# A change to a kernel

A Trainium2 kernel in raw Bass. Each change is traced through the code before it is run; then its result is given, and at the end why.

## The inputs

The reference program's inputs, by name, type and shape:

~~~text
L0_attn_resid: float32 [4, 1024, 256]
L0_attn_norm_w: float32 [256]
L0_attn_skip_w: float32 [512, 256]
L0_attn_in_w: float32 [512, 256]
L0_attn_conv_w: float32 [512, 4]
L0_attn_conv_b: float32 [512]
L0_attn_wd1: float32 [128, 512]
L0_attn_wd2: float32 [512, 128]
L0_attn_wd2_b: float32 [512]
L0_attn_wB: float32 [16, 512]
L0_attn_wC: float32 [16, 512]
L0_attn_A_log: float32 [512, 16]
L0_attn_W_D: float32 [512]
L0_attn_out_w: float32 [256, 512]
L0_ffn_Wr: float32 [256, 8]
L0_ffn_W1: float32 [8, 256, 512]
L0_ffn_V1: float32 [8, 256, 512]
L0_ffn_W2: float32 [8, 512, 256]
~~~

## The kernel

This version passes the check below. Parts that the changes do not touch are left out, as marked.

~~~python
import concourse.bass as bass
from concourse import mybir
from contextlib import ExitStack
F32 = mybir.dt.float32
I32 = mybir.dt.int32
ALU = mybir.AluOpType
ACT = mybir.ActivationFunctionType
AX = mybir.AxisListType
P = 128
BATCH, SEQ, D = 4, 1024, 256
E, N, R, TAPS = 512, 16, 128, 4
EXPERTS, FF, TOPK = 8, 512, 2
EPS = 1e-5
TOKENS = BATCH * SEQ
KD, KE = D // P, E // P
CH = 256
SUB = CH // P
CHUNKS = TOKENS // CH
# ... lines 19 to 25 stand in the diff
WE = KD * FF
assert WE == (FF // P) * D
F_PLACES = [1, 4, 6, 8, 10, 11, 13, 14, 16, 17, 20, 21, 22, 23, 24, 25, 26, 28]
B_PLACES = [(5, ("B1",)), (7, ("B2", 0)), (7, ("CV", 0)), (9, ("B2", 1)), (9, ("CV", 1)), (10, ("X2", 0)),
            (12, ("CV", 2)), (14, ("CV", 3)), (15, ("X2", 1)), (18, ("B3",)), (19, ("B4",)), (20, ("SP",)),
# ... lines 31 to 37 stand in the diff
def pieces(c):
    at = [[] for _ in range(2 * N)]
    if c >= 1:
        for k, piece in O_PLACES:
            at[k].append(piece + (c - 1,) if len(piece) > 1 else (piece[0], 0, c - 1))
    if c + 1 < CHUNKS:
# ... lines 44 to 54 stand in the diff
        at[29].append(("FB", -1))
    elif c < LAST_FFN:
        for k, place in enumerate(F_PLACES):
            at[place].append((("FA", "FB", "FC")[k % 3], TPC * (c - FIRST_FFN) + k // 3))
    elif c == LAST_FFN:
        at[F_PLACES[0]].append(("FA", JT))
        at[F_PLACES[1]].append(("FC", JT))
        for t in range(len(F_PLACES) - 2):
            at[F_PLACES[2 + t]].append(("S", t))
    else:
        first = len(F_PLACES) - 2
        late = [k for k in F_PLACES if k > LAST_O]
        rest = list(range(first, TT - 2))
        for t, k in zip(rest, F_PLACES[:len(rest) - len(late)] + late):
# ... lines 69 to 75 stand in the diff
def ahead(t):
    if t == 0 or t == TT - SUB:
        return [t, t + 1]
    return [] if t + 1 in (TT - SUB, TT) else [t + 1]
def banks_of(piece):
    kind = piece[0]
    if kind == "B2":
        return ["G"] if piece[1] == 0 else ["V"]
    if kind == "O3":
        return ["H"] if piece[1] == 0 else ["V"]
    if kind == "FA":
        return (["H"] if piece[1] < JT else []) + (["G"] if piece[1] > 0 else [])
    if kind == "FB":
        return (["V"] if piece[1] >= 0 else []) + (["X"] if piece[1] + 1 < JT else [])
# ... lines 90 to 96 stand in the diff
    order = list(prologue())
    begins = {}
    uses, count = {}, {"H": 0, "V": 0, "X": 0, "G": 0}
    def walk(piece):
# ... lines 101 to 103 left out
    for piece in order:
# ... lines 105 to 110 left out
    for piece in epilogue():
        walk(piece)
    return uses, begins
def mamba_moe(nc, x, norm_w, skip_wT, in_wT, conv_w, conv_b, wd1T, wd2T, wd2_b, wBCT, A_log, W_D, out_wT,
# ... lines 115 to 117 left out
    with ctx:
        def sb(name, shape, dt=F32):
            return ctx.enter_context(nc.sbuf_tensor(name, shape, dt))
        def sem(name):
            return ctx.enter_context(nc.semaphore(name))
# ... lines 123 to 130 left out
        inw = sb("inw", [P, KD, E])
        skw = sb("skw", [P, KD, E])
        wd1 = sb("wd1", [P, KE, R])
        wd2 = sb("wd2", [P, E])
        wbc = sb("wbc", [P, KE, 2 * N])
        outw = sb("outw", [P, KE, D])
        wrt = sb("wrt", [P, KD, EXPERTS])
        cw = sb("cw", [P, KE, TAPS])
        cb = sb("cb", [P, KE])
        db = sb("db", [P, KE])
        Am = sb("Am", [P, KE, N])
        WD = sb("WD", [P, KE])
        nw = sb("nw", [P, KD])
        idn = sb("idn", [P, P])
        edge = sb("edge", [P, KE, TAPS - 1])
        st6 = sb("st6", [P, 2, 6])
# ... lines 147 to 150 left out
        nmr = sb("nmr", [P, TT])
# ... lines 152 to 159 left out
        xch = sb("xch", [P, 2, SUB, D])
# ... lines 161 to 166 left out
        x2 = sb("x2", [P, 2, KE, CH])
        delta = sb("delta", [P, 2, KE, CH])
        uT = sb("uT", [P, 2, SUB, E])
        yac = sb("yac", [P, 2, SUB, E])
        y1 = sb("y1", [P, KE, CH])
        BC = sb("BC", [P, 2, SUB, 2 * N])
        dtT = sb("dtT", [P, CH])
        carry = sb("carry", [P, N, KE])
        aexp = sb("aexp", [P, 2, KE, CH])
        ub = sb("ub", [P, 2, SUB, E])
        hb = sb("hb", [P, 2, KE, CH])
        tok = sb("tok", [P, 4, D])
        xT = sb("xT", [P, 2, KD, P])
        th = sb("th", [P, FF])
        g1 = sb("g1", [P, FF])
        vs = sb("vs", [P, FF])
        gT = sb("gT", [P, FF])
        mst = sb("mst", [P, 2, D])
        xall = w1[:, :].rearrange("p (t d) -> p t d", t=TT)
        rt = v1[:, :].rearrange("p (k t e) -> p k t e", k=WE * EXPERTS // (TT * EXPERTS), t=TT)
        trim = w2[:, 0:P]
        ones = w2[:, P:2 * P]
        csts = w2[:, 2 * P:2 * P + cst.shape[1]]
# ... lines 190 to 196 stand in the diff
        ld_w = sem("ld_w")
        ld_xch = [sem("ld_xch0"), sem("ld_xch1")]
        zero_set = sem("zero_set")
        zeroed = sem("zeroed")
        wprep = sem("wprep")
        aprep = sem("aprep")
# ... lines 203 to 207 left out
        halo = sem("halo")
# ... lines 209 to 215 left out
        dlt = sem("dlt")
        uu = sem("uu")
        tqo = sem("tqo")
# ... lines 219 to 224 stand in the diff
        s_cc = sem("s_cc")
        s_hT = sem("s_hT")
        s_acc = sem("s_acc")
# ... lines 228 to 234 stand in the diff
        y_out = [sem("y_out0"), sem("y_out1")]
        gat = [sem(f"gat{i}") for i in range(2)]
        ld_s = [sem("ld_s0"), sem("ld_s1")]
# ... lines 238 to 240 left out
        gbuf = [g1[:, :], vs[:, :]]
        sbuf_x = [tok[:, 0, :], tok[:, 1, :]]
        sbuf_m = [tok[:, 2, :], tok[:, 3, :]]
        def at_least(eng, s, value):
            if value > 0:
                eng.wait_ge(s, value)
        def wait_full(eng, b, piece):
            at_least(eng, full[b], USES[b, piece] + 1)
        def wait_free(eng, b, piece):
# ... lines 250 to 256 stand in the diff
                sp.dma_start(xall[:, t:t + 8, :], x_rows[t * P:(t + 8) * P, :].rearrange("(t p) d -> p t d", p=P)).then_inc(ld_x[t // 8], 16)
            def load_chunk(c):
                if c >= 2:
                    wait_full(sp, "G", ("B1", 0, c - 2))
                sp.dma_start(xch[:, c % 2, :, :], x_rows[c * CH:(c + 1) * CH, :].rearrange("(s p) d -> p s d", p=P)).then_inc(ld_xch[c % 2], 16)
            def load_tile(j):
                if j >= 2:
                    wait_full(sp, "X", ("FB", j - 3))
                sp.dma_start(tok[:, j % 2, :], xbuf[j * P:(j + 1) * P, :]).then_inc(ld_xs[j % 2], 16)
            def do(piece):
                kind = piece[0]
                if kind == "B1" and piece[2] + 1 < CHUNKS:
                    load_chunk(piece[2] + 1)
                elif kind == "O3":
                    s, c = piece[1], piece[2]
                    wait_taken(sp, "HV"[s], piece)
                    t = SUB * c + s
                    sp.dma_start(mbuf[t * P:(t + 1) * P, :], mst[:, s, :]).then_inc(m_out[s], 16)
                elif kind == "R" and piece[1] < 8:
                    sp.wait_ge(zero_set, 2)
                    a0, a1 = piece[1] * JT // 8, (piece[1] + 1) * JT // 8
                    sp.dma_start(xbuf.rearrange("(p a) d -> p a d", p=P)[:, a0:a1, :],
                                 gT[:, 0:D].unsqueeze(1).to_broadcast([P, a1 - a0, D])).then_inc(zeroed, 16)
                elif kind == "D" and piece[1] == TT // 2 - 1:
                    sp.wait_ge(xn_r, 2 * TT)
                    sp.dma_start(w1[:, :].rearrange("p (e k f) -> p e k f", e=EXPERTS, k=KD), W1.rearrange("e (k p) f -> p e k f", p=P)).then_inc(ld_w, 16)
                elif kind == "RB":
                    sp.wait_ge(stat, STAT_END)
# ... lines 285 to 292 stand in the diff
                    load_tile(piece[1] + 2)
                elif kind == "FC" and piece[1] > 0:
                    j = piece[1] - 1
                    wait_taken(sp, "X", piece)
                    sp.dma_start(ybuf[j * P:(j + 1) * P, :], tok[:, 2 + j % 2, :]).then_inc(y_out[j % 2], 16)
                elif kind == "S":
                    t = piece[1]
                    if t == 0:
                        for k in range(2):
                            sp.wait_ge(y_out[k], 16 * JT // 2)
                    for tn in ahead(t):
                        i = tn % 2
                        sp.wait_ge(m_out[i], 16 * (tn // 2 + 1))
                        at_least(sp, o_out[i], 16 * (tn // 2))
                        sp.dma_start(sbuf_x[i], x_rows[tn * P:(tn + 1) * P, :]).then_inc(ld_s[i], 16)
# ... lines 308 to 316 stand in the diff
            for c in range(CHUNKS):
                for place in pieces(c):
                    for piece in place:
# ... lines 320 to 322 left out
            for i in range(2):
                sp.wait_ge(o_out[i], 16 * TT // 2)
                sp.wait_ge(m_out[i], 16 * TT // 2)
# ... lines 326 to 351 stand in the diff
                    act.wait_ge(stat, step[g])
# ... lines 353 to 359 stand in the diff
                    act.wait_ge(dlt, c + 1)
                for e in range(KE):
# ... lines 362 to 367 stand in the diff
                    c = piece[2]
                    act.wait_ge(ld_xch[c % 2], 16 * (c // 2 + 1))
                    for s in range(SUB):
                        t = SUB * c + s
                        nc.scalar.activation(xch[:, c % 2, s, :], xch[:, c % 2, s, :], ACT.Identity,
                                             bias=nm2[:, t:t + 1], scale=s2[:, t:t + 1]).then_inc(z_done, 1)
# ... lines 374 to 376 left out
                    for k in range(KD):
                        ins = nc.scalar.activation(rnT[:, c % 2, k, :], bank["G"][:, k * CH:(k + 1) * CH], ACT.Identity,
                                                   scale=nw[:, k:k + 1])
                    ins.then_inc(free["G"], 1)
                elif kind == "B2":
                    q, c = piece[1], piece[2]
                    b = "G" if q == 0 else "V"
# ... lines 384 to 389 stand in the diff
                        nc.scalar.activation(xin[:, :, 0:TAPS - 1], src, ACT.Copy).then_inc(halo, 1)
                    act.wait_ge(halo, c + 1)
                    wait_full(act, b, piece)
                    nc.scalar.activation(xin[:, 2 * q:2 * q + 2, TAPS - 1:], bank[b][:, :].rearrange("p (k t) -> p k t", k=2),
                                         ACT.Copy).then_inc(free[b], 1)
                elif kind == "X2":
                    q, c = piece[1], piece[2]
                    act.wait_ge(conv, KE * c + 2 * q + 2)
                    at_least(act, x2r, 2 * c + q)
                    nc.scalar.activation(tqB[:, :, :], xc[:, 2 * q:2 * q + 2, :], ACT.Tanh, scale=0.5).then_inc(tqb, 1)
# ... lines 400 to 406 stand in the diff
                    nc.scalar.activation(dtT[:, :], bank["G"][:, 0:CH], ACT.Copy)
                    nc.scalar.activation(BC[:, c % 2, :, :], bank["G"][:, CH:CH + SUB * 2 * N].rearrange("p (s n) -> p s n", s=SUB),
                                         ACT.Copy).then_inc(free["G"], 1)
                elif kind == "B4":
                    c = piece[2]
                    if c >= 1:
                        at_least(act, dlt, c)
                    if c >= 2:
                        wait_full(act, "V", ("O3", 1, c - 2))
                        act.wait_ge(uu, c - 1)
                    for q, b in enumerate("HV"):
                        wait_full(act, b, piece)
                        for i in range(2):
                            e = 2 * q + i
                            nc.scalar.activation(y1[:, e, :], bank[b][:, i * CH:(i + 1) * CH], ACT.Abs,
                                                 bias=db[:, e:e + 1]).then_inc(spx, 1)
                            ins = nc.scalar.activation(delta[:, c % 2, e, :], bank[b][:, i * CH:(i + 1) * CH], ACT.Relu,
                                                       bias=db[:, e:e + 1])
                        ins.then_inc(free[b], 1)
                elif kind == "SP":
                    c = piece[2]
                    act.wait_ge(spx, 6 * c + 4)
                    nc.scalar.activation(y1[:, :, :], y1[:, :, :], ACT.Exp, scale=-1.0).then_inc(spx, 1)
                    act.wait_ge(spx, 6 * c + 5)
# ... lines 431 to 437 stand in the diff
                elif kind == "O2":
                    q, c = piece[1], piece[2]
                    wait_full(act, "G", piece)
                    at_least(act, gate, 2 * c + q)
                    nc.scalar.activation(tqO[:, :, :], bank["G"][:, :].rearrange("p (k t) -> p k t", k=2), ACT.Tanh,
                                         scale=0.5).then_inc(tqo, 1)
                elif kind == "O3":
                    s, c = piece[1], piece[2]
                    b = "HV"[s]
                    t = SUB * c + s
                    wait_full(act, b, piece)
                    at_least(act, m_out[s], 16 * c)
                    nc.scalar.activation(mst[:, s, :], bank[b][:, 0:D], ACT.Identity, bias=nmr[:, t:t + 1]).then_inc(free[b], 1)
                elif kind == "R":
# ... lines 452 to 462 stand in the diff
                                                 ACT.Copy).then_inc(free["HV"[k]], 1)
                elif kind == "RA":
                    act.wait_ge(stat, STAT_LOGITS)
# ... lines 466 to 476 stand in the diff
                    if j < JT:
                        wait_full(act, "H", piece)
                        nc.scalar.activation(th[:, :], bank["H"][:, :], ACT.Tanh, scale=0.5).then_inc(s_th, 1)
# ... lines 480 to 484 left out
                elif kind == "FB":
                    j = piece[1]
                    if j + 1 < JT:
# ... lines 488 to 490 left out
                        nc.scalar.activation(xT[:, (j + 1) % 2, :, :], bank["X"][:, 0:D].rearrange("p (k t) -> p k t", k=KD),
                                             ACT.Copy).then_inc(free["X"], 1)
                    if j >= 0:
                        wait_full(act, "V", piece)
                        nc.scalar.activation(vs[:, :], bank["V"][:, :], ACT.Copy).then_inc(free["V"], 1)
                elif kind == "FC" and piece[1] > 0:
# ... lines 497 to 510 stand in the diff
                for n in range(N):
                    if N * c + n + 1 < N * CHUNKS:
                        exps(N * c + n + 1)
                    for piece in at[2 * n] + at[2 * n + 1]:
                        do(piece)
            for piece in epilogue():
                do(piece)
        @block.gpsimd
# ... lines 519 to 537 stand in the diff
                kind = piece[0]
                if kind == "CV" and piece[2] not in DVE_CONV:
                    e, c = piece[1], piece[2]
                    b = "G" if e < 2 else "V"
                    wait_taken(pool, b, ("B2", e // 2, c))
                    if c >= 1:
                        wait_full(pool, "V", ("B5", 0, c - 1))
                    first = 6 * (KE * (c - len([k for k in DVE_CONV if k < c])) + e)
                    def product(dst, w, add):
                        return nc.gpsimd.tensor_scalar(dst, xin[:, e, w:w + CH], cw[:, e, w:w + 1], add,
                                                       ALU.mult, ALU.mult if w else ALU.add)
                    product(xc[:, e, :], 0, cb[:, e:e + 1]).then_inc(cvs, 1)
# ... lines 550 to 558 left out
                    pool.wait_ge(conv, KE * c + e + 1)
                elif kind == "DL":
                    c = piece[2]
                    pool.wait_ge(spx, 6 * c + 6)
                    wait_taken(pool, "V", ("B4", 0, c))
                    nc.gpsimd.tensor_tensor(delta[:, c % 2, :, :], delta[:, c % 2, :, :], y1[:, :, :], ALU.add).then_inc(dlt, 1)
                elif kind == "U":
# ... lines 566 to 568 left out
                    nc.gpsimd.tensor_tensor(xc[:, :, :], delta[:, c % 2, :, :], x2[:, c % 2, :, :], ALU.mult).then_inc(uu, 1)
                elif kind == "O2":
# ... lines 571 to 573 left out
                    nc.gpsimd.tensor_tensor(y1[:, 2 * q:2 * q + 2, :], y1[:, 2 * q:2 * q + 2, :], tqO[:, :, :],
                                            ALU.mult).then_inc(gate, 1)
                elif kind == "D":
                    if piece[1] == 0:
                        pool.wait_ge(zeroed, 16 * 8)
                        pool.wait_ge(stat, STAT_END)
                    for t in (2 * piece[1], 2 * piece[1] + 1):
                        pool.wait_ge(xn_r, TT + t + 1)
# ... lines 582 to 588 stand in the diff
                    wait_taken(pool, "H", ("FA", j))
                    nc.gpsimd.tensor_tensor(vs[:, :], g1[:, :], vs[:, :], ALU.mult).then_inc(s_g, 1)
                elif kind == "S":
                    t = piece[1]
# ... lines 593 to 595 left out
                    for tn in ahead(t):
                        at_least(pool, sums, 3 * (tn - 1))
                        for k, sl in enumerate((sl1, sl2)):
                            nc.gpsimd.indirect_dma_start(
                                out=gbuf[tn % 2][:, k * D:(k + 1) * D], out_offset=None, in_=ybuf,
                                in_offset=bass.IndirectOffsetOnAxis(ap=sl[:, tn:tn + 1], axis=0)).then_inc(gat[tn % 2], 16)
# ... lines 602 to 604 left out
            for c in range(CHUNKS):
                at = pieces(c)
                for n in range(N):
                    u = N * c + n
                    if u + 1 < N * CHUNKS:
                        products(u + 1)
                    for piece in at[2 * n]:
                        do(piece)
                    pool.wait_ge(s_scan, 4 * u + 4)
                    nc.gpsimd.tensor_copy(carry[:, n, :], hb[:, u % 2, :, CH - 1]).then_inc(s_cc, 1)
                    for piece in at[2 * n + 1]:
                        do(piece)
            for piece in epilogue():
# ... lines 618 to 627 stand in the diff
                        for i in range(2):
                            e = 2 * q + i
                            mm = pe.transpose(bps[q][:, i * CH + s * P:i * CH + (s + 1) * P],
                                              ub[:, u % 2, s, e * P:(e + 1) * P], idn[:, :])
                    mm.then_inc(s_bT, 1)
            def turn_states(u):
                pe.wait_ge(s_scan, 4 * u + 4)
                for s in range(SUB):
                    at_least(pe, s_acc, 2 * (u - 1) + s + 1)
                    for e in range(KE):
                        mm = pe.transpose(hps[s][:, e * P:(e + 1) * P], hb[:, u % 2, e, s * P:(s + 1) * P], idn[:, :])
                    mm.then_inc(s_hT, 1)
            def do(piece):
                kind = piece[0]
                if kind == "B1":
                    c = piece[2]
                    wait_free(pe, "G", piece)
                    for s in range(SUB):
                        pe.wait_ge(z_done, SUB * c + s + 1)
                        for k in range(KD):
                            mm = pe.transpose(bank["G"][:, k * CH + s * P:k * CH + (s + 1) * P],
                                              xch[:, c % 2, s, k * P:(k + 1) * P], idn[:, :])
                    mm.then_inc(full["G"], 1)
                elif kind == "B2" or kind == "O2":
                    q, c = piece[1], piece[2]
                    b = "G" if q == 0 or kind == "O2" else "V"
                    w = inw if kind == "B2" else skw
                    wait_free(pe, b, piece)
                    wait_taken(pe, "G", ("B1", 0, c))
# ... lines 657 to 659 left out
                            mm = pe.matmul(bank[b][:, i * CH:(i + 1) * CH], w[:, k, e * P:(e + 1) * P],
                                           rnT[:, c % 2, k, :], start=(k == 0), stop=(k == KD - 1))
                    mm.then_inc(full[b], 1)
                elif kind == "B3":
# ... lines 664 to 669 stand in the diff
                        for k in range(KE):
                            mm = pe.matmul(bank["G"][:, CH + s * 2 * N:CH + (s + 1) * 2 * N], x2[:, c % 2, k, s * P:(s + 1) * P],
                                           wbc[:, k, :], start=(k == 0), stop=(k == KE - 1))
                    mm.then_inc(full["G"], 1)
                elif kind == "B4":
                    c = piece[2]
                    wait_taken(pe, "G", ("B3", 0, c))
                    for q, b in enumerate("HV"):
                        wait_free(pe, b, piece)
                        for i in range(2):
                            e = 2 * q + i
                            mm = pe.matmul(bank[b][:, i * CH:(i + 1) * CH], wd2[:, e * P:(e + 1) * P], dtT[:, :],
                                           start=True, stop=True)
                        mm.then_inc(full[b], 1)
                elif kind == "B5":
                    c = piece[2]
                    pe.wait_ge(uu, c + 1)
                    for s, b in enumerate("HV"):
# ... lines 688 to 691 left out
                elif kind == "O1":
                    c = piece[2]
                    pe.wait_ge(s_acc, 2 * N * (c + 1))
                    for q, b in enumerate("HV"):
                        wait_free(pe, b, piece)
                        for s in range(SUB):
                            for i in range(2):
                                e = 2 * q + i
                                mm = pe.transpose(bank[b][:, i * CH + s * P:i * CH + (s + 1) * P],
                                                  yac[:, c % 2, s, e * P:(e + 1) * P], idn[:, :])
                        mm.then_inc(full[b], 1)
                elif kind == "O3":
# ... lines 704 to 707 left out
                    for k in range(KE):
                        mm = pe.matmul(bank[b][:, 0:D], y1[:, k, s * P:(s + 1) * P], outw[:, k, :],
                                       start=(k == 0), stop=(k == KE - 1))
# ... lines 711 to 725 stand in the diff
                                mm = pe.transpose(bank["HV"[k]][:, kd * P:(kd + 1) * P], tok[:, t % 4, kd * P:(kd + 1) * P], idn[:, :])
                            mm.then_inc(full["HV"[k]], 1)
                elif kind == "RP":
                    pe.wait_ge(stat, STAT_MASK)
                    pe.wait_ge(ones_set, 1)
                    for b, w in (("H", trim), ("V", ones)):
                        wait_free(pe, b, piece)
                        pe.matmul(bank[b][:, 0:TT * EXPERTS], w, rt[:, 7].rearrange("p t e -> p (t e)"), start=True, stop=True).then_inc(full[b], 1)
                elif kind == "FA":
                    j = piece[1]
                    if j < JT:
# ... lines 737 to 741 left out
                        wait_free(pe, "H", piece)
# ... lines 743 to 745 left out
                        mm.then_inc(full["H"], 1)
# ... lines 747 to 752 left out
                elif kind == "FB":
# ... lines 754 to 762 left out
                    if j >= 0:
                        wait_free(pe, "V", piece)
# ... lines 765 to 767 left out
                        mm.then_inc(full["V"], 1)
# ... lines 769 to 779 left out
            for c in range(CHUNKS):
                at = pieces(c)
                for n in range(N):
# ... lines 783 to 788 left out
                    for piece in at[2 * n + 1]:
                        do(piece)
            turn_states(N * CHUNKS - 1)
# ... lines 792 to 794 left out
        def _(dve):
            done = [0]
            def link(ins):
                done[0] += 1
                ins.then_inc(stat, 1)
                dve.wait_ge(stat, done[0])
            v = nc.vector
            v.memset(ones, 1.0).then_inc(ones_set, 1)
# ... lines 803 to 812 stand in the diff
                mean, var = mv[:, t0:t1, 0], mv[:, t0:t1, 1]
                root, under, rs, s, r = (a[:, t0:t1] for a in (sq, ta, rstd, s2, r1))
                def inverse_root(dst):
                    link(v.reciprocal(dst, root))
                    link(v.tensor_tensor(root, dst, dst, ALU.mult))
                    link(v.tensor_tensor(root, root, under, ALU.mult))
                    link(v.tensor_scalar(root, root, -0.5, 1.5, ALU.mult, ALU.add))
                    link(v.tensor_tensor(dst, dst, root, ALU.mult))
                link(v.tensor_scalar(under, var, EPS, None, ALU.add))
                dve.wait_ge(sact, 2 * g + 1)
                inverse_root(rs)
                link(v.tensor_tensor(r, rs, rs, ALU.mult))
                link(v.tensor_tensor(r, r, var, ALU.mult))
                link(v.tensor_scalar(under, r, EPS, None, ALU.add))
                assert done[0] == STAT_RMS[g]
                dve.wait_ge(sact, 2 * g + 2)
                inverse_root(s)
                link(v.tensor_tensor(s, s, rs, ALU.mult))
                link(v.scalar_tensor_tensor(out=nmr[:, t0:t1], in0=mean, scalar=-1.0, in1=rs, op0=ALU.mult, op1=ALU.mult))
                link(v.scalar_tensor_tensor(out=nm2[:, t0:t1], in0=mean, scalar=-1.0, in1=s, op0=ALU.mult, op1=ALU.mult))
# ... lines 833 to 839 stand in the diff
                at_least(dve, s_cc, u - 1)
                for e in range(KE):
                    dve.wait_ge(s_a, 4 * u + e + 1)
                    if e % 2 == 0:
                        dve.wait_ge(s_bT, 2 * u + e // 2 + 1)
                    first = 0.0 if c % CPB == 0 else carry[:, n, e:e + 1]
                    v.tensor_tensor_scan(hb[:, u % 2, e, :], aexp[:, u % 2, e, :], bps[e // 2][:, (e % 2) * CH:(e % 2 + 1) * CH],
                                         first, ALU.mult, ALU.add).then_inc(s_scan, 1)
            def sum_states(u):
                c, n = divmod(u, N)
                if n == 0 and c >= 2:
                    wait_full(dve, "V", ("O1", 0, c - 2))
                for s in range(SUB):
                    dve.wait_ge(s_hT, 2 * u + s + 1)
                    at_least(dve, s_acc, 2 * (u - 1) + s + 1)
                    scale = BC[:, c % 2, s, N + n:N + n + 1]
# ... lines 856 to 892 left out
            def router_slots():
# ... lines 894 to 899 left out
                wait_full(dve, "H", ("RP",))
                wait_full(dve, "V", ("RP",))
                v.tensor_copy(tot, bank["V"][:, 0:TT * EXPERTS].rearrange("p (t e) -> p t e", t=TT)).then_inc(free["V"], 1)
                wait_taken(dve, "V", ("RP",))
# ... lines 904 to 914 left out
                v.tensor_tensor(slot, inc, bank["H"][:, 0:TT * EXPERTS].rearrange("p (t e) -> p t e", t=TT), ALU.add).then_inc(free["H"], 1)
                wait_taken(dve, "H", ("RP",))
# ... lines 917 to 931 left out
            def do(piece):
                kind = piece[0]
                if kind == "CV" and piece[2] in DVE_CONV:
                    e, c = piece[1], piece[2]
                    b = "G" if e < 2 else "V"
                    wait_taken(dve, b, ("B2", e // 2, c))
                    if c >= 1:
                        wait_full(dve, "V", ("B5", 0, c - 1))
                    first = 3 * (KE * len([k for k in DVE_CONV if k < c]) + e)
                    v.tensor_scalar(xc[:, e, :], xin[:, e, 0:CH], cw[:, e, 0:1], cb[:, e:e + 1],
                                    ALU.mult, ALU.add).then_inc(cvd, 1)
                    for w in range(1, TAPS):
                        dve.wait_ge(cvd, first + w)
                        v.scalar_tensor_tensor(out=xc[:, e, :], in0=xin[:, e, w:w + CH], scalar=cw[:, e, w:w + 1],
                                               in1=xc[:, e, :], op0=ALU.mult, op1=ALU.add).then_inc(cvd if w < TAPS - 1 else conv, 1)
                elif kind == "X2":
# ... lines 948 to 951 left out
                    v.scalar_tensor_tensor(out=x2[:, c % 2, 2 * q:2 * q + 2, :], in0=tqB[:, :, :], scalar=1.0,
                                           in1=xc[:, 2 * q:2 * q + 2, :], op0=ALU.add, op1=ALU.mult).then_inc(x2r, 1)
                elif kind == "O1":
                    c = piece[2]
                    if c >= 1:
                        wait_full(dve, "V", ("O3", 1, c - 1))
                    dve.wait_ge(dlt, min(c + 2, CHUNKS))
                    for q, b in enumerate("HV"):
                        wait_full(dve, b, piece)
                        for i in range(2):
                            e = 2 * q + i
                            ins = v.scalar_tensor_tensor(out=y1[:, e, :], in0=x2[:, c % 2, e, :], scalar=WD[:, e:e + 1],
                                                         in1=bank[b][:, i * CH:(i + 1) * CH], op0=ALU.mult, op1=ALU.add)
                        ins.then_inc(free[b], 1)
                elif kind == "O2":
                    q, c = piece[1], piece[2]
                    dve.wait_ge(tqo, 2 * c + q + 1)
# ... lines 969 to 975 stand in the diff
                elif kind == "FA" and piece[1] < JT:
                    j = piece[1]
                    dve.wait_ge(s_th, j + 1)
                    at_least(dve, s_g, j)
                    v.scalar_tensor_tensor(out=g1[:, :], in0=th[:, :], scalar=1.0, in1=bank["H"][:, :],
                                           op0=ALU.add, op1=ALU.mult).then_inc(free["H"], 1)
                elif kind == "S":
# ... lines 983 to 985 left out
                    v.scalar_tensor_tensor(out=sbuf_m[i], in0=sbuf_x[i], scalar=r1[:, t:t + 1], in1=sbuf_m[i],
                                           op0=ALU.mult, op1=ALU.add).then_inc(sums, 1)
                    dve.wait_ge(gat[i], 32 * (t // 2 + 1))
                    for k, wt in enumerate((wt1, wt2)):
# ... lines 990 to 996 stand in the diff
                at = pieces(c)
                for n in range(N):
                    u = N * c + n
                    scans(u)
                    for piece in at[2 * n]:
# ... lines 1002 to 1004 left out
                    for piece in at[2 * n + 1]:
                        do(piece)
            sum_states(N * CHUNKS - 1)
            for piece in epilogue():
                do(piece)
def kernel(L0_attn_resid, L0_attn_norm_w, L0_attn_skip_w, L0_attn_in_w, L0_attn_conv_w, L0_attn_conv_b, L0_attn_wd1,
# ... lines 1011 to 1019 left out
    arrays = {
# ... lines 1021 to 1026 left out
        "cst": np.tile(table, (P, 1)),
# ... lines 1028 to 1035 left out
~~~

## The check

Each version is built for the chip and then run in the instruction-level simulator with its race detector on. The run must end, and the outputs must be finite and agree with the reference within bounds. A version can fail by a data race, a semaphore race, a deadlock, NaN or inf, wrong values, a read of memory that it has not written, or a refusal by the build. The simulator fills memory that was never written with NaN and refuses most reads of bytes that still belong to an earlier tile. The race detector takes semaphore waits and drains, with what follows from them, as order. Queue order serves between TensorE's matmuls and transposes, except in the row-tile case below; on another engine it does not order a compute instruction's write after an earlier compute instruction's read, whatever the distance. It also counts as data races, when nothing orders them, two engines on one PSUM bank and 32-partition quadrant, reads included; two matmuls from different row tiles of one tiling mode into one bank and quadrant; and two Pool instructions in which different Q7 cores both read or both write the same 16 partitions, the cores being counted from each operand's start partition. A wait on an engine's compute instruction covers its earlier compute instructions. Most reads of SBUF or PSUM bytes last written under another tensor's name are refused, padding included.

## Change 1, to the kernel above

~~~diff
--- before.py
+++ after.py
@@ -19,7 +19,7 @@
 CPB = SEQ // CH
 TT = TOKENS // P
 JT = TOKENS * TOPK // P + EXPERTS
-GROUPS = ((0, 8), (8, TT))
+GROUPS = ((0, SUB), (SUB, TT))
 STAT_VAR, STAT_RMS, STAT_LN = (1, 19), (9, 27), (18, 36)
 STAT_LOGITS, STAT_MASK, STAT_END = 39, 58, 76
 SLOTS = JT * P
@@ -31,7 +31,11 @@
             (21, ("DL",)), (23, ("U",)), (27, ("B5",))]
 O_PLACES = [(2, ("O1",)), (3, ("O2", 0)), (5, ("O2", 1)), (12, ("O3", 0)), (15, ("O3", 1))]
 LAST_O = 15
-DVE_CONV = (1, 2)
+R_PLACES = [1, 3, 4, 6, 8, 9, 11, 13, 14, 16, 17, 18, 20, 21, 22, 23, 24, 25]
+DVE_CONV = (0, 1, 2, 15)
+ACT_PRODUCTS = (1, 14)
+RA_PLACES = (26, 28, 29)
+RING = 8
 FIRST_FFN, LAST_FFN = 2, 14
 TPC = JT // (LAST_FFN - FIRST_FFN)
 assert TPC * 3 == len(F_PLACES)
@@ -44,11 +48,11 @@
         for k, piece in B_PLACES:
             at[k].append(piece + (c + 1,) if len(piece) > 1 else (piece[0], 0, c + 1))
     if c == 0:
-        for i in range(TT // 2 + 1):
-            at[F_PLACES[i]].append(("R", i))
-        at[28].append(("RA",))
-        at[29].append(("RP",))
-        at[30].append(("RB",))
+        for i in range(TT // 2 + 2):
+            at[R_PLACES[i]].append(("R", i))
+        at[RA_PLACES[0]].append(("RA",))
+        at[RA_PLACES[1]].append(("RP",))
+        at[RA_PLACES[2]].append(("RB",))
     elif c == 1:
         for i in range(TT // 2):
             at[F_PLACES[i]].append(("D", i))
@@ -69,7 +73,14 @@
             at[k].append(("S", t))
     return at
 def prologue():
-    return [(p + (0,) if len(p) > 1 else (p[0], 0, 0)) for _, p in B_PLACES]
+    b2 = [("B2", q, 0) for q in range(KE // 2)]
+    convs = [("CV", e, 0) for e in range(KE)]
+    x2 = [("X2", q, 0) for q in range(KE // 2)]
+    return [("B1", 0, 0)] + b2 + convs + x2 + [(k, 0, 0) for k in ("B3", "B4", "SP", "DL", "U")] + [("ST",), ("B5", 0, 0)]
+def gpsimd_products(u):
+    return 2 * (u + 1) - scalar_products(u)
+def scalar_products(u):
+    return sum(min(max(u + 1 - N * c, 0), N) for c in ACT_PRODUCTS)
 def epilogue():
     return [(p + (CHUNKS - 1,) if len(p) > 1 else (p[0], 0, CHUNKS - 1)) for _, p in O_PLACES] + \
         [("S", TT - 2), ("S", TT - 1)]
@@ -90,7 +101,7 @@
     if kind == "FC":
         return ["X"] if piece[1] > 0 else []
     if kind == "R":
-        return ["H", "V"] if piece[1] < TT // 2 else []
+        return ["H", "V"] if 1 <= piece[1] <= TT // 2 else []
     return {"B1": ["G"], "B3": ["G"], "B4": ["H", "V"], "B5": ["H", "V"], "O1": ["H", "V"], "O2": ["G"],
             "RP": ["H", "V"]}.get(kind, [])
 def count_uses():
@@ -190,7 +201,9 @@
         bps = [ctx.enter_context(nc.psum_tensor(f"bps{i}", [P, 512], F32)) for i in range(2)]
         hps = [ctx.enter_context(nc.psum_tensor(f"hps{i}", [P, 512], F32)) for i in range(2)]
         bank = {b: ctx.enter_context(nc.psum_tensor(f"bank{b}", [P, 512], F32)) for b in "HVXG"}
+        ld_first = sem("ld_first")
         ld_small = sem("ld_small")
+        ld_late = sem("ld_late")
         ld_x = [sem(f"ld_x{i}") for i in range(4)]
         bst = sem("bst")
         ones_set = sem("ones_set")
@@ -219,6 +232,7 @@
         gate = sem("gate")
         m_out = [sem("m_out0"), sem("m_out1")]
         s_ub = sem("s_ub")
+        s_uba = sem("s_uba")
         s_bT = sem("s_bT")
         s_a = sem("s_a")
         s_scan = sem("s_scan")
@@ -228,7 +242,7 @@
         xn_r = sem("xn_r")
         xTr = sem("xTr")
         lgt = sem("lgt")
-        disp = [sem(f"disp{i}") for i in range(4)]
+        disp = [sem(f"disp{i}") for i in range(RING)]
         ld_xs = [sem("ld_xs0"), sem("ld_xs1")]
         s_th = sem("s_th")
         s_g = sem("s_g")
@@ -250,7 +264,9 @@
             at_least(eng, free[b], USES[b, piece])
         def wait_taken(eng, b, piece):
             at_least(eng, free[b], USES[b, piece] + 1)
-        NSMALL = 18
+        FIRST_LOADS, SMALL_LOADS, LATE_LOADS = 5, 7, 5
+        ring = [tok[:, k, :] for k in range(4)] + [g1[:, 0:D], g1[:, D:2 * D], vs[:, 0:D], vs[:, D:2 * D]]
+        assert len(ring) == RING
         @block.sync
         def _(sp):
             def load_quarter(t):
@@ -285,8 +301,8 @@
                     sp.dma_start(v1[:, :].rearrange("p (e k f) -> p e k f", e=EXPERTS, k=KD), V1.rearrange("e (k p) f -> p e k f", p=P)).then_inc(ld_w, 16)
                     sp.dma_start(w2[:, :].rearrange("p (e k f) -> p e k f", e=EXPERTS, k=FF // P), W2.rearrange("e (k p) f -> p e k f", p=P)).then_inc(ld_w, 16)
                 elif kind == "FB" and piece[1] == -1:
-                    for i in range(4):
-                        sp.wait_ge(disp[i], 16 * 2 * TT // 4)
+                    for i in range(RING):
+                        sp.wait_ge(disp[i], 16 * 2 * TT // RING)
                     load_tile(0)
                     load_tile(1)
                 elif kind == "FA" and piece[1] + 2 < JT:
@@ -308,9 +324,11 @@
                         sp.dma_start(sbuf_m[i], mbuf[tn * P:(tn + 1) * P, :]).then_inc(ld_s[i], 16)
                     sp.wait_ge(sums, 3 * (t + 1))
                     sp.dma_start(out_rows[t * P:(t + 1) * P, :], sbuf_m[t % 2]).then_inc(o_out[t % 2], 16)
-            load_quarter(0)
             load_chunk(0)
-            for t in range(8, TT, 8):
+            sp.dma_start(inw[:, :, :], in_wT.rearrange("(k p) e -> p k e", p=P)).then_inc(ld_first, 16)
+            sp.dma_start(wd1[:, :, :], wd1T.rearrange("(k p) r -> p k r", p=P)).then_inc(ld_small, 16)
+            sp.dma_start(wd2[:, :], wd2T).then_inc(ld_small, 16)
+            for t in range(0, TT, 8):
                 load_quarter(t)
             for piece in prologue():
                 do(piece)
@@ -326,26 +344,20 @@
                 sp.wait_ge(y_out[i], 16 * JT // 2)
         @block.scalar
         def _(act):
-            for dst, src in [
-                (idn[:, :], ident), (trim, tri), (csts, cst),
-                (inw[:, :, :], in_wT.rearrange("(k p) e -> p k e", p=P)),
-                (skw[:, :, :], skip_wT.rearrange("(k p) e -> p k e", p=P)),
-                (wd1[:, :, :], wd1T.rearrange("(k p) r -> p k r", p=P)),
-                (wd2[:, :], wd2T),
-                (wbc[:, :, 0:N], wBCT[0].rearrange("(k p) n -> p k n", p=P)),
-                (wbc[:, :, N:2 * N], wBCT[1].rearrange("(k p) n -> p k n", p=P)),
-                (outw[:, :, :], out_wT.rearrange("(k p) d -> p k d", p=P)),
-                (wrt[:, :, :], Wr.rearrange("(k p) e -> p k e", p=P)),
-                (cw[:, :, :], conv_w.rearrange("(k p) w -> p k w", p=P)),
-                (cb[:, :], conv_b),
-                (db[:, :], wd2_b),
-                (Am[:, :, :], A_log.rearrange("(k p) n -> p k n", p=P)),
-                (WD[:, :], W_D),
-                (nw[:, :], norm_w),
-            ]:
-                act.dma_start(dst, src).then_inc(ld_small, 16)
-            act.wait_ge(ld_small, 16 * (NSMALL - 1))
-            nc.scalar.activation(Am[:, :, :], Am[:, :, :], ACT.Exp).then_inc(aprep, 1)
+            for done, loads in (
+                (ld_first, [(idn[:, :], ident), (nw[:, :], norm_w),
+                            (cw[:, :, :], conv_w.rearrange("(k p) w -> p k w", p=P)), (cb[:, :], conv_b)]),
+                (ld_small, [(Am[:, :, :], A_log.rearrange("(k p) n -> p k n", p=P)),
+                            (wbc[:, :, 0:N], wBCT[0].rearrange("(k p) n -> p k n", p=P)),
+                            (wbc[:, :, N:2 * N], wBCT[1].rearrange("(k p) n -> p k n", p=P)),
+                            (db[:, :], wd2_b), (WD[:, :], W_D)]),
+                (ld_late, [(outw[:, :, :], out_wT.rearrange("(k p) d -> p k d", p=P)),
+                           (wrt[:, :, :], Wr.rearrange("(k p) e -> p k e", p=P)),
+                           (skw[:, :, :], skip_wT.rearrange("(k p) e -> p k e", p=P)),
+                           (trim, tri), (csts, cst)]),
+            ):
+                for dst, src in loads:
+                    act.dma_start(dst, src).then_inc(done, 16)
             def roots(g):
                 t0, t1 = GROUPS[g]
                 for step in (STAT_VAR, STAT_RMS):
@@ -353,7 +365,7 @@
                     nc.scalar.activation(sq[:, t0:t1], ta[:, t0:t1], ACT.Sqrt).then_inc(sact, 1)
                 act.wait_ge(stat, STAT_LN[g])
             roots(0)
-            act.wait_ge(wprep, 6)
+            act.wait_ge(ld_first, 16 * FIRST_LOADS)
             def exps(u):
                 c, n = divmod(u, N)
                 if n == 0:
@@ -362,6 +374,11 @@
                     at_least(act, s_scan, 4 * (u - 2) + e + 1)
                     nc.scalar.activation(aexp[:, u % 2, e, :], delta[:, c % 2, e, :], ACT.Exp,
                                          scale=Am[:, e, n:n + 1]).then_inc(s_a, 1)
+                if c in ACT_PRODUCTS:
+                    wait_taken(act, "V", ("B5", 0, c))
+                    act.wait_ge(s_bT, 2 * (u - 1))
+                    nc.scalar.activation(ub[:, u % 2, 1, :], uT[:, c % 2, 1, :], ACT.Identity,
+                                         scale=BC[:, c % 2, 1, n:n + 1]).then_inc(s_uba, 1)
             def do(piece):
                 kind = piece[0]
                 if kind == "B1":
@@ -384,6 +401,8 @@
                     at_least(act, conv, KE * c)
                     if q == 0:
                         if c % CPB == 0:
+                            if c == 0:
+                                act.wait_ge(zero_set, 2)
                             src = edge[:, :, :]
                         else:
                             src = xin[:, :, CH:CH + TAPS - 1]
@@ -400,7 +419,8 @@
                 elif kind == "B3":
                     c = piece[2]
                     wait_full(act, "G", piece)
-                    at_least(act, s_ub, 2 * N * (c - 1))
+                    at_least(act, s_ub, gpsimd_products(N * (c - 1) - 1))
+                    at_least(act, s_uba, scalar_products(N * (c - 1) - 1))
                     at_least(act, s_acc, 2 * N * (c - 1))
                     if c >= 1:
                         wait_full(act, "V", ("B4", 0, c - 1))
@@ -431,7 +451,8 @@
                     nc.scalar.activation(y1[:, :, :], y1[:, :, :], ACT.Ln, bias=1.0).then_inc(spx, 1)
                 elif kind == "B5":
                     c = piece[2]
-                    at_least(act, s_ub, 2 * N * (c - 1))
+                    at_least(act, s_ub, gpsimd_products(N * (c - 1) - 1))
+                    at_least(act, s_uba, scalar_products(N * (c - 1) - 1))
                     for s, b in enumerate("HV"):
                         wait_full(act, b, piece)
                         nc.scalar.activation(uT[:, c % 2, s, :], bank[b][:, :], ACT.Copy).then_inc(free[b], 1)
@@ -452,11 +473,12 @@
                     i = piece[1]
                     if i < TT // 2:
                         if i >= 2:
-                            wait_full(act, "V", ("R", i - 2))
+                            wait_full(act, "V", ("R", i - 1))
                         for t in (2 * i, 2 * i + 1):
                             nc.scalar.activation(tok[:, t % 4, :], xall[:, t, :], ACT.Identity, bias=nmr[:, t:t + 1],
                                                  scale=rstd[:, t:t + 1]).then_inc(xn_r, 1)
-                        for k, t in enumerate((2 * i, 2 * i + 1)):
+                    if 1 <= i <= TT // 2:
+                        for k, t in enumerate((2 * i - 2, 2 * i - 1)):
                             wait_full(act, "HV"[k], piece)
                             at_least(act, lgt, t - 1)
                             nc.scalar.activation(xT[:, k, :, :], bank["HV"[k]][:, 0:D].rearrange("p (k t) -> p k t", k=KD),
@@ -466,11 +488,11 @@
                     nc.scalar.activation(rt[:, 1], rt[:, 0], ACT.Exp).then_inc(sact, 1)
                 elif kind == "D":
                     for t in (2 * piece[1], 2 * piece[1] + 1):
-                        if t < 4:
-                            wait_full(act, "V", ("R", TT // 2 - 1))
+                        if t < RING:
+                            wait_full(act, "V", ("R", TT // 2))
                         else:
-                            act.wait_ge(disp[t % 4], 16 * 2 * (t // 4))
-                        nc.scalar.activation(tok[:, t % 4, :], xall[:, t, :], ACT.Identity, bias=nmr[:, t:t + 1],
+                            act.wait_ge(disp[t % RING], 16 * 2 * (t // RING))
+                        nc.scalar.activation(ring[t % RING], xall[:, t, :], ACT.Identity, bias=nmr[:, t:t + 1],
                                              scale=rstd[:, t:t + 1]).then_inc(xn_r, 1)
                 elif kind == "FA":
                     j = piece[1]
@@ -497,14 +519,18 @@
                     j = piece[1] - 1
                     wait_full(act, "X", piece)
                     if j < 2:
-                        act.wait_ge(disp[2 + j % 2], 16 * 2 * TT // 4)
+                        act.wait_ge(disp[2 + j % 2], 16 * 2 * TT // RING)
                     else:
                         act.wait_ge(y_out[j % 2], 16 * (j // 2))
                     nc.scalar.activation(tok[:, 2 + j % 2, :], bank["X"][:, 0:D], ACT.Copy).then_inc(free["X"], 1)
             for piece in prologue():
                 if piece == ("X2", 0, 0):
+                    act.wait_ge(ld_small, 16 * SMALL_LOADS)
+                    nc.scalar.activation(Am[:, :, :], Am[:, :, :], ACT.Exp).then_inc(aprep, 1)
+                if piece == ("ST",):
                     roots(1)
                 do(piece)
+            act.wait_ge(wprep, 5)
             exps(0)
             for c in range(CHUNKS):
                 at = pieces(c)
@@ -519,19 +545,19 @@
         def _(pool):
             nc.gpsimd.memset(gT[:, :], 0.0).then_inc(zero_set, 1)
             nc.gpsimd.memset(edge[:, :, :], 0.0).then_inc(zero_set, 1)
-            pool.wait_ge(ld_small, 16 * (NSMALL - 1))
-            for w, k in ((wd1[:, :, :], 0.5), (wbc[:, :, 0:N], 0.25), (wbc[:, :, N:2 * N], 0.5), (WD[:, :], 0.5),
-                         (outw[:, :, :], 0.5)):
+            pool.wait_ge(ld_small, 16 * SMALL_LOADS)
+            for w, k in ((wd1[:, :, :], 0.5), (wbc[:, :, 0:N], 0.25), (wbc[:, :, N:2 * N], 0.5), (WD[:, :], 0.5)):
                 nc.gpsimd.tensor_scalar(w, w, k, 1.0, ALU.mult, ALU.mult).then_inc(wprep, 1)
             pool.wait_ge(aprep, 1)
             nc.gpsimd.tensor_scalar(Am[:, :, :], Am[:, :, :], -1.0, 1.0, ALU.mult, ALU.mult).then_inc(wprep, 1)
-            pool.wait_ge(wprep, 6)
+            pool.wait_ge(ld_late, 16 * LATE_LOADS)
+            nc.gpsimd.tensor_scalar(outw[:, :, :], outw[:, :, :], 0.5, 1.0, ALU.mult, ALU.mult).then_inc(wprep, 1)
             def products(u):
                 c, n = divmod(u, N)
                 if n == 0:
                     wait_taken(pool, "V", ("B5", 0, c))
                 at_least(pool, s_bT, 2 * (u - 1))
-                for s in range(SUB):
+                for s in range(1 if c in ACT_PRODUCTS else SUB):
                     nc.gpsimd.tensor_scalar(ub[:, u % 2, s, :], uT[:, c % 2, s, :], BC[:, c % 2, s, n:n + 1], 1.0,
                                             ALU.mult, ALU.mult).then_inc(s_ub, 1)
             def do(piece):
@@ -582,7 +608,7 @@
                         for sl in (sl1, sl2):
                             nc.gpsimd.indirect_dma_start(
                                 out=xbuf, out_offset=bass.IndirectOffsetOnAxis(ap=sl[:, t:t + 1], axis=0),
-                                in_=tok[:, t % 4, :], in_offset=None).then_inc(disp[t % 4], 16)
+                                in_=ring[t % RING], in_offset=None).then_inc(disp[t % RING], 16)
                 elif kind == "FB" and piece[1] >= 0:
                     j = piece[1]
                     wait_taken(pool, "V", piece)
@@ -618,10 +644,10 @@
                 do(piece)
         @block.tensor
         def _(pe):
-            pe.wait_ge(ld_small, 16 * (NSMALL - 1))
-            pe.wait_ge(wprep, 6)
+            pe.wait_ge(ld_first, 16 * FIRST_LOADS)
             def turn_products(u):
-                pe.wait_ge(s_ub, 2 * u + 2)
+                pe.wait_ge(s_ub, gpsimd_products(u))
+                at_least(pe, s_uba, scalar_products(u))
                 for q in range(2):
                     at_least(pe, s_scan, 4 * (u - 1) + 2 * q + 2)
                     for s in range(SUB):
@@ -664,6 +690,8 @@
                     c = piece[2]
                     wait_free(pe, "G", piece)
                     pe.wait_ge(x2r, 2 * c + 2)
+                    if c == 0:
+                        pe.wait_ge(wprep, 5)
                     for k in range(KE):
                         pe.matmul(bank["G"][:, 0:CH], wd1[:, k, :], x2[:, c % 2, k, :], start=(k == 0), stop=(k == KE - 1))
                     for s in range(SUB):
@@ -711,15 +739,17 @@
                     mm.then_inc(full[b], 1)
                 elif kind == "R":
                     i = piece[1]
-                    if i > 0:
-                        for k, t in enumerate((2 * i - 2, 2 * i - 1)):
+                    if i == 0:
+                        pe.wait_ge(wprep, 6)
+                    if i >= 2:
+                        for k, t in enumerate((2 * i - 4, 2 * i - 3)):
                             wait_taken(pe, "HV"[k], ("R", i - 1))
                             for kd in range(KD):
                                 mm = pe.matmul(bank["X"][:, t * EXPERTS:(t + 1) * EXPERTS], xT[:, k, kd, :], wrt[:, kd, :],
                                                start=(kd == 0), stop=(kd == KD - 1))
                             mm.then_inc(lgt, 1)
-                    if i < TT // 2:
-                        for k, t in enumerate((2 * i, 2 * i + 1)):
+                    if 1 <= i <= TT // 2:
+                        for k, t in enumerate((2 * i - 2, 2 * i - 1)):
                             wait_free(pe, "HV"[k], piece)
                             pe.wait_ge(xn_r, t + 1)
                             for kd in range(KD):
@@ -803,10 +833,12 @@
             def statistics(g):
                 t0, t1 = GROUPS[g]
                 for t in range(t0, t1):
-                    if t % 8 == 0:
+                    if g == 0:
+                        dve.wait_ge(ld_xch[0], 16)
+                    elif t == t0 or t % 8 == 0:
                         dve.wait_ge(ld_x[t // 8], 16)
                     at_least(dve, bst, 2 * t - 2)
-                    v.bn_stats(st6[:, t % 2, :], xall[:, t, :]).then_inc(bst, 1)
+                    v.bn_stats(st6[:, t % 2, :], xch[:, 0, t, :] if g == 0 else xall[:, t, :]).then_inc(bst, 1)
                     dve.wait_ge(bst, 2 * t + 1)
                     v.bn_aggr(mv[:, t, :], st6[:, t % 2, :]).then_inc(bst, 1)
                 dve.wait_ge(bst, 2 * t1)
@@ -833,7 +865,6 @@
                 link(v.tensor_scalar(r, rs, 1.0, None, ALU.add))
                 assert done[0] == STAT_LN[g]
             statistics(0)
-            statistics(1)
             def scans(u):
                 c, n = divmod(u, N)
                 at_least(dve, s_hT, 2 * (u - 1))
@@ -969,7 +1000,10 @@
                     v.scalar_tensor_tensor(out=tqO[:, :, :], in0=tqO[:, :, :], scalar=1.0,
                                            in1=bank["G"][:, :].rearrange("p (k t) -> p k t", k=2),
                                            op0=ALU.add, op1=ALU.mult).then_inc(free["G"], 1)
+                elif kind == "ST":
+                    statistics(1)
                 elif kind == "RA":
+                    dve.wait_ge(wprep, 6)
                     router_choice()
                 elif kind == "RB":
                     router_slots()
@@ -990,7 +1024,7 @@
                         dve.wait_ge(sums, 3 * t + k + 1)
                         v.scalar_tensor_tensor(out=sbuf_m[i], in0=gbuf[i][:, k * D:(k + 1) * D], scalar=wt[:, t:t + 1],
                                                in1=sbuf_m[i], op0=ALU.mult, op1=ALU.add).then_inc(sums, 1)
-            dve.wait_ge(wprep, 6)
+            dve.wait_ge(ld_first, 16 * FIRST_LOADS)
             for piece in prologue():
                 do(piece)
             for c in range(CHUNKS):
~~~

### Trace

Step 1. The diff, in order.
- GROUPS becomes ((0,2),(2,32)); the STAT constants stay.
- New R_PLACES, RA_PLACES, RING = 8, ACT_PRODUCTS = (1,14); DVE_CONV gains chunks 0 and 15.
- R has 18 pieces; RA/RP/RB move to places 26/28/29. The prologue is rewritten with ("ST",).
- New counters gpsimd_products and scalar_products; R uses H and V for i = 1..16.
- New semaphores ld_first, ld_late, s_uba; disp grows to 8. The ring adds halves of g1 and vs.
- SP loads inw, wd1, wd2, then all of xall. ACT loads form three groups. Am's Exp moves to X2.
- exps gains ub[:, u%2, 1, :]; Pool makes only s = 0 in those chunks.
- B2 waits zero_set; B3/B5 waits are recounted; wprep waits move per engine.
- Group 0 statistics read xch; group 1 runs at ST.

Step 2. Load counts. ld_first: inw on SP plus idn, nw, cw, cb on ACT make 5, waited at 80. ld_small: wd1, wd2 plus Am, two wbc halves, db, WD make 7, waited at 112. ld_late: outw, wrt, skw, trim, csts make 5, waited at 80. Every wait takes the whole total, so partial completion of one DMA cannot stand in for another.

Step 3. Does each weight reach its reader? PE uses idn and inw after ld_first. B3 at c = 0 waits wprep 5: four scaled weights and Am. Pool waited ld_small before them, so wd2 for B4 follows. ACT waits 112 before X2, which covers db in B4. outw is the sixth wprep; PE waits 6 at R 0, place 1 of chunk 0, while O2 and O3 first come in chunk 1. Pool's ld_late wait precedes that sixth increment, so skw, wrt and trim are ordered too. DVE reads WD first in O1 of chunk 1, after `dve.wait_ge(wprep, 6)` at RA; csts is covered by the same wait for the router. Pool has no direct ld_first wait for cw, but its first conv is c = 3 and `wait_taken(pool, b, ...)` follows an ACT that waited ld_first.

Step 4. Startup cycle? Pool waits aprep from ACT at X2. ACT reaches X2 after B1 and B2, needing zero_set 2 (issued by Pool before its waits) and conv 2 from DVE. DVE needs ld_first and B2 taken, nothing from Pool. DVE's order is CV, X2, ST; ACT's is X2, B3, B4, SP, ST. PE B3 needs wprep 5, which follows aprep. There is no cycle.

Step 5. Statistics. For g = 0, DVE waits ld_xch[0] at 16 and reads xch tiles 0 and 1. ACT overwrites xch in B1 only after roots(0) has waited stat 18, issued after those reads. For g = 1, t = 2 takes the `t == t0` arm and waits ld_x[0]; 8, 16 and 24 follow. bst at t = 2 needs 2, already there. The link count does not depend on group width, so 19, 27 and 36 hold; sact reaches 3 and 4 in roots(1). Chunk 1's nm2 and s2 and every nmr and rstd for R come after ACT's wait on stat 36. xall tiles 0 and 1 are read only by ACT in R, and DVE's ld_x[0] wait precedes that stat.

Step 6. Conv on DVE. At c = 0, cvd starts at 0; each e gives 3 cvd and 1 conv. At c = 15 the index is 3, so first = 48 for e = 0, matching 3·4·3 = 36 only if three earlier chunks count 12 each: `3 * (KE * 3 + 0)` is 36, so the 48 was a slip and 36 agrees with what was incremented. Pool at c = 3 starts at 6·4·(3−3) = 0. Could DVE's conv for 15 fill a wait meant for Pool's 14? B2 of 15 on ACT waits conv 60 before it releases the bank that DVE waits for. It cannot. xc reuse is held by B5 of chunk 14.

Step 7. ACT products. u = 16: gpsimd_products = 34 − 1 = 33 and scalar = 1; Pool has issued 32 + 1. u = 31: 48 and 16. u = 32: 66 − 16 = 50, Pool 48 + 2. At u = 255 (end of chunk 15) scalar = 32 and gpsimd = 480 = 14·32 + 2·16. B3 at c = 3 asks for u = 31: 48 and 16. At c = 0, u = −17 gives −32 and 0, and at_least skips both.

Is the ACT read of BC and uT ordered after its own writes? `wait_taken(act, "V", ("B5", 0, c))` waits on a later ACT instruction, covering B3 as well. exps(16) runs at n = 15, after B5 at place 27. Reuse of ub waits s_bT 2(u−1), after turn_products(u−2). Rewriting BC or uT waits s_uba. The new s_bT wait adds no cycle: the preceding exps already waited for all four scans of u−2, and those waited for the same s_bT values. Activation with a [P,1] scale in SBUF is legal.

Step 8. Router pipeline. R i writes tok slots 2i%4 and up; for i ≥ 2 it waits full V of R i−1, which transposed tiles 2i−4 and 2i−3, the old occupants. At i = 2 the key ("R", 1) exists. PE transposes tiles 2i−2 and 2i−1 at i, and matmuls 2i−4 and 2i−3 at i, after R i−1 is taken. At i = 17 PE does tiles 30 and 31, so lgt reaches 32. xT[k] for tile t waits lgt t−1, i.e. tile t−2 consumed. R 17 sits at 25, RA at 26, B5 at 27, RP at 28: the bank order comes from the same walk. DVE finishes RA before RP's STAT_MASK wait needs it, and RB at 29 follows. router_choice's lgt wait is left out.

Step 9. Ring. D fills t%8; t < 8 waits V of R 16, the last transpose from tok. t = 8 waits disp[0] at 32, t = 31 disp[7] at 96; each tile adds 32, ending at 128 per slot. SP at FB −1 waits 128 on all eight. Is g1 in DVE's FA 0, or vs in ACT's FB 0, written while a scatter still reads it? The route is SP's eight waits, load_tile, PE transpose, xT, PE matmul, s_th or full V, then the write. PE's ld_xs line is left out, but its data need is unchanged. FC's 128 matches. g1 and vs are written under their own names before the scatter reads them.

Step 10. Remaining items. ("ST",) maps to no bank and matches no `kind == "S"` test. R_PLACES has 18 entries for 18 pieces. SBUF does not grow; ten semaphores at most are new, and 256 exist according to the Trainium skill's overview.

Step 11. Weighing. No fault was met in the printed lines. The riskiest new access is ACT's ub write with its BC and uT reads; it is closed by the `wait_taken` on B5 and `act.wait_ge(s_bT, 2 * (u - 1))`, with the recounted B3/B5 waits on reuse. Second is g1/vs as ring slots, closed by SP's wait over all RING semaphores. The forecast is a pass, with residual doubt in the omitted router and PE loop lines.

Verdict before the run: it passes the check (chance of passing: 86 in 100).

### Result

The version passed the check.

## Why change 1 passed

A near version failed with a data race:

~~~text
RaceCondition: Single-core race (core 0)
READ(edge) without proper synchronization with prior op WRITE(edge) which is Pool instruction #6, but this READ is only synchronized with Pool instructions through #4.
Prior Instruction I-4919 :  PL Memset out=[dt.float32@edge_set:[[12, 128], [1, 12]]] mode=Const constant=0  update:S[zero_set]++1
Current Instruction I-694 : ACT Activation out=[dt.float32@xin_set:[[1036, 128], [259, 4], [1, 3]]] in=[dt.float32@edge_set:[[12, 128], [1, 12]], 0, 1, 0] func=ActivationFunctionType.Copy  update:S[halo]++1
~~~

From that version to this one:

~~~diff
--- before.py
+++ after.py
@@ -402,4 +402,6 @@
                     if q == 0:
                         if c % CPB == 0:
+                            if c == 0:
+                                act.wait_ge(zero_set, 2)
                             src = edge[:, :, :]
                         else:
~~~

The easiest place to break was the first read of `edge`. Pool writes it with `nc.gpsimd.memset(edge[:, :, :], 0.0).then_inc(zero_set, 1)`, and ACT copies it into `xin` in B2 at c = 0.

The passing kernel ordered the two through `act.wait_ge(wprep, 6)` after `roots(0)`. Pool's `wprep` increments come after both memsets, and a wait on an engine's compute instruction covers its earlier compute instructions (the stated check).

The change swaps that wait for `act.wait_ge(ld_first, 16 * FIRST_LOADS)`, which counts only DMAs. ACT's new `act.wait_ge(wprep, 5)` stands after the prologue, too late for B2 at c = 0. No other printed ACT wait before that copy needs the `edge` memset.

The near version lacked `act.wait_ge(zero_set, 2)`. Its message names the pair: the Pool Memset on `edge` as instruction #6, and an ACT Activation with Copy, synchronized with Pool only through #4. The version here adds exactly that wait. The value 2 matters, since the `gT` memset gives the first increment and the `edge` memset the second. Later `edge` reads, at c = 4, 8 and 12, follow this wait on ACT.

The rule that decides it comes from the message and the stated check: a cross-engine read needs a semaphore wait that covers its writer. Without the wait the chip would have no stated order either; not run there.

The trace in hindsight. The pass was reached without giving the deciding reason. Step 4 mentions "needing zero_set 2" only while looking for a cycle. Step 11 ranks the `ub` write and the g1/vs ring first, and no step says that `edge` lost its `wprep` cover.

Step 5 is false in "xall tiles 0 and 1 are read only by ACT in R": D also reads `xall[:, t, :]`, for t = 0 and 1 in its first piece. That read is on ACT too, after the same stat wait, so the conclusion stands.

Step 6 is false in "first = 48"; the index 3 gives 3·(4·3 + 0) = 36, as the step itself then corrects.

The result settles, for this checker, the router and PE loop lines that step 11 left in doubt.

To carry over. When a change replaces an engine's broad start-up wait with narrower ones, list every buffer whose writer the old wait covered, such as `edge` behind `wprep`, and find a new wait before each first read.
